# A change to a kernel

A Trainium2 kernel in raw Bass. Each change is traced through the code before it is run; then its result is given, and at the end why.

## The inputs

From the reference program:

~~~python
kernel_name = 'mk_decoder_preln_d1_seqx_r8_6a9439'
~~~

The reference program's inputs, by name, type and shape:

~~~text
x: float32 [4, 256, 128]
ctx_1024: float32 [4, 64, 128]
L0_attn_w_qkv: float32 [128, 384]
L0_attn_ln_w: float32 [128]
L0_attn_w_proj: float32 [128, 128]
L0_xattn_ln_gamma: float32 [128]
L0_xattn_ln_beta: float32 [128]
L0_xattn_w_q: float32 [128, 1024]
L0_xattn_w_kv: float32 [128, 2048]
L0_xattn_w_out: float32 [1024, 128]
L0_xattn_b_out: float32 [128]
L0_xattn_gate: float32 [1]
L0_ffn_router_w: float32 [16, 128]
L0_ffn_bias: float32 [16]
L0_ffn_gate_w: float32 [16, 128, 128]
L0_ffn_up_w: float32 [16, 128, 128]
L0_ffn_down_w: float32 [16, 128, 128]
L0_ffn_sh_gate_w: float32 [128, 256]
L0_ffn_sh_up_w: float32 [128, 256]
L0_ffn_sh_down_w: float32 [256, 128]
~~~

## The kernel

This version passes the check below. Parts that the changes do not touch are left out, as marked.

~~~python
from contextlib import ExitStack
import concourse.bass as bass
from concourse import mybir
F32 = mybir.dt.float32
F32R = mybir.dt.float32r
ALU = mybir.AluOpType
ACT = mybir.ActivationFunctionType
AX = mybir.AxisListType
P = 128
QUAD = 32
def decoder_layer(
    nc: bass.Bass,
# ... lines 13 to 33 left out
):
    B, T, D = x_in.shape
    NT = B * T // P
    TPB = T // P
    LS = 32
    HD = 8
    H1 = D // HD
# ... lines 41 to 43 left out
    VA = HR * (HD + 1)
    CTX = ctx_in.shape[1]
    INNER = w_q.shape[1]
    DH = 64
    H2 = INNER // DH
    NPAIR = H2 // 2
    E, _, F = gate_w.shape
    NSH = sh_gate_w.shape[1] // F
    NE = E + NSH
    NGRP = 4
    EPG = E // NGRP
    TOPK = 4
    CHUNK = 512
    NCH = B * T // CHUNK
    TPC = CHUNK // P
    RING = 4
# ... lines 60 to 62 left out
    assert D == P and F == P and CTX == 64 and HR == 4 and NR * QUAD == P and LS == QUAD
    with ExitStack() as ctx:
# ... lines 65 to 68 left out
        wide = ctx.enter_context(nc.psum_tensor("banks", [P, 8, 512], F32))
        bank = [wide[:, i, :] for i in range(8)]
        wqkv_sb = sb("wqkv_sb", [P, 3 * D])
        wproj_sb = sb("wproj_sb", [P, D])
        wq_sb = sb("wq_sb", [P, INNER])
        wkv_sb = sb("wkv_sb", [P, 2 * INNER])
        wout_sb = sb("wout_sb", [P, NPAIR, D])
# ... lines 76 to 78 left out
        row = sb("row", [1, D])
        rowb = sb("rowb", [P, E + 1])
        rw_sb = sb("rw_sb", [E, D])
        rwT = sb("rwT", [P, E])
        ctx_sb = sb("ctx_sb", [P, 2, D])
        gu_w = sb("gu_w", [P, RING, 2, F])
        gu_hi = sb("gu_hi", [P, RING, 2, F], F32R)
        gu_lo = sb("gu_lo", [P, RING, 2, F], F32R)
        dn_w = sb("dn_w", [P, NE, D])
# ... lines 88 to 94 left out
        x = sb("x", [P, NT, D])
# ... lines 96 to 100 left out
        xn2 = sb("xn2", [P, NT, D])
        xn3 = sb("xn3", [P, 2, D])
        act = sb("act", [P, 4, CHUNK])
        xn1 = act[:, 0:2, :].rearrange("p a (b d) -> p (a b) d", d=D)
        xnT = act[:, 2:4, :].rearrange("p a (b q) -> p (a b) q", q=2 * P)
        sq = sb("sq", [P, 2, 2, 2, D])
# ... lines 107 to 109 left out
        q_raw = sb("q_raw", [P, B, 2, D])
        kn = sb("kn", [P, B, 2, D])
# ... lines 112 to 122 left out
        wqT = sb("wqT", [P, NPAIR, D])
        kv_sb = sb("kv_sb", [P, NPAIR, 2, B * CTX])
        qk_fold = sb("qk_fold", [P, B, H2, CTX])
        vo_fold = sb("vo_fold", [P, NPAIR, B, D])
# ... lines 127 to 133 left out
        x3T = sb("x3T", [P, 2, P])
        x3hi = sb("x3hi", [P, NT * P], F32R)
        x3lo = sb("x3lo", [P, NT * P], F32R)
        eneg = sb("eneg", [P, NT, E])
        score = sb("score", [P, NT, E])
        biased = sb("biased", [P, NT, E])
        r_a = sb("r_a", [P, NT, E])
        r_b = sb("r_b", [P, NT, E])
        r_c = sb("r_c", [P, NT, E])
# ... lines 143 to 151 left out
        combine = sb("combine", [P, NT, E])
        zero_col = sb("zero_col", [P, 2])
        keep = sb("keep", [P, NT, E])
# ... lines 155 to 168 left out
        gu_l = [sem(f"gu_loaded{i}") for i in range(RING)]
        dn_l = sem("dn_loaded")
# ... lines 171 to 225 left out
        p2T_s = sem("p2_transposed")
        p2Tc_s = sem("p2T_copied")
        o2_s = sem("out2")
        res2_s = sem("residual2")
        wsplit_hi = sem("w_hi")
        wsplit_lo = sem("w_lo")
        x3T_s = sem("x3T_copied")
        x3hi_s = sem("x3hi")
        x3lo_s = sem("x3lo")
        lg_s = sem("logits")
        eneg_s = sem("exp_logits")
        route = sem("route_step")
        comb_s = sem("combine_ready")
        h_s = sem("h_done")
        u_s = sem("u_done")
        sil_s = sem("silu_done")
        g_s = sem("act_done")
        y_s = sem("down_done")
        acc_s = sem("accumulated")
        XA = [bank[n] for n in (0, 1, 6, 7)]
        XB = [bank[n] for n in (2, 3, 4, 5)]
        PV, P1T = bank[4], bank[5]
        FOLD = 6
# ... lines 249 to 261 stand in the diff
            0: ([("kv", 2)], [("kv", 3)]),
            1: ([("A", 0)], [("kv", 4)]),
            2: ([("kv", 5)], [("A", 1)]),
            3: ([("kv", 6)], [("A", 2)]),
            4: ([("kv", 7)], [("A", 3)]),
            5: ([("VW", 0)], []),
            6: ([("VW", 1)], [("x2", 0)]),
            7: ([("VW", 2)], [("x2", 1)]),
            8: ([("VW", 3)], [("x2", 2)]),
            9: ([("rw", 0)], []),
            10: ([("x2", 3)], []),
        }
        units = units_before + [u for i in sorted(units_at) for us in units_at[i] for u in us]
        unit_no = {u: n for n, u in enumerate(units)}
        STEPS = 2 * NT + 3
        def fold_banks(u):
            if u[0] == "ctx":
                return {7}
            if u[0] == "wq":
                return {4, 5}
            if u[0] == "kv":
                return {2 + u[1] if u[1] < 2 else FOLD + u[1] % 2}
            if u[0] in ("x2", "rw"):
# ... lines 285 to 293 left out
        def _(sp):
            xt = x_in.rearrange("b (n p) d -> b p n d", p=P)
            def load_expert(e, slot):
                ed = bass.ds(e, 1)
                sp.dma_start(gu_w[:, slot, 0, :], gate_w[ed].rearrange("e d f -> (e d) f")).then_inc(gu_l[slot], 16)
                sp.dma_start(gu_w[:, slot, 1, :], up_w[ed].rearrange("e d f -> (e d) f")).then_inc(gu_l[slot], 16)
# ... lines 300 to 307 left out
            sp.dma_start(rowb[:, E:E + 1], gate.partition_broadcast(P)).then_inc(rowb_l, 16)
            sp.dma_start(rowb[:, 0:E], router_bias.partition_broadcast(P)).then_inc(rowb_l, 16)
# ... lines 310 to 315 left out
            for n in range(NSH):
                sp.dma_start(gu_w[:, n, 0, :], sh_gate_w[:, n * F:(n + 1) * F]).then_inc(gu_l[n], 16)
                sp.dma_start(gu_w[:, n, 1, :], sh_up_w[:, n * F:(n + 1) * F]).then_inc(gu_l[n], 16)
            for e in range(RING - NSH):
                load_expert(e, NSH + e)
            sp.dma_start(dn_w[:, 0:NSH, :], sh_down_w.rearrange("(e f) d -> f e d", f=F)).then_inc(dn_l, 16)
            sp.dma_start(dn_w[:, NSH:NE, :], down_w.rearrange("e f d -> f e d")).then_inc(dn_l, 16)
            with sp.Fori(0, TURNS - 1) as it:
                for m in range(RING):
                    sp.wait_ge(wsplit_lo, it * RING + (m + 1))
                    load_expert(it * RING + (RING - NSH + m), m)
            for n in range(TURNS * RING, NE):
                sp.wait_ge(wsplit_lo, n - RING + 1)
                load_expert(n - NSH, n % RING)
            ot = out.rearrange("b (n p) d -> (b n) p d", p=P)
            for t in range(NT):
                sp.wait_ge(acc_s, NT * E + t + 1)
# ... lines 333 to 339 left out
        def _(pool):
            def norm_scale(n, t, scale, eps):
                pool.wait_ge(mv_s[n], t + 1)
                pool.tensor_scalar(ve[:, n, t, :], mv[:, n, t, 1:2], scale, eps, ALU.mult, ALU.add).then_inc(ve_s[n], 1)
# ... lines 344 to 376 left out
            def rms(p):
                pool.wait_ge(ss_s, p + 1)
                pool.tensor_scalar(ms[:, p, :], ss[:, p, :], 1.0 / D, RMS_EPS, ALU.mult, ALU.add).then_inc(ms_s, 1)
# ... lines 380 to 400 left out
            def split_weights(n, slot, turn):
                pool.wait_ge(gu_l[slot], turn * 32 + 32)
                pool.tensor_tensor(gu_hi[:, slot, :, :], gu_w[:, slot, :, :],
                                   zero_col[:, :].unsqueeze(2).to_broadcast([P, 2, F]), ALU.add).then_inc(wsplit_hi, 1)
                pool.wait_ge(wsplit_hi, n + 1)
                pool.tensor_tensor(gu_lo[:, slot, :, :], gu_w[:, slot, :, :], gu_hi[:, slot, :, :].bitcast(F32),
                                   ALU.subtract).then_inc(wsplit_lo, 1)
            norm_scale_pair(0)
            norm_scale_pair(1)
            norm_scale_pair(2)
            rms(0)
            norm_scale_pair(3)
            rms(1)
            causal_mask()
            rms(2)
            value_ones()
            rms(3)
            late_constants()
            for i in range(STEPS):
                if 2 <= i < NT + 2:
                    norm_scale(1, i - 2, 1.0 + LN_EPS, LN_EPS * LN_EPS)
                    norm_apply(1, i - 2, xn2[:, i - 2, :])
                if 3 <= i < 3 + RING:
                    split_weights(i - 3, i - 3, 0)
                if i == NT:
                    norm_p2(pool, 0)
                if NT + 3 <= i < 2 * NT + 3:
                    norm_scale(2, i - NT - 3, 1.0, LN_EPS)
                    norm_apply(2, i - NT - 3, xn3[:, (i - NT - 3) % 2, :])
                if NT + 2 <= i < 2 * NT:
                    norm_p2(pool, i - NT - 1)
# ... lines 432 to 438 stand in the diff
                split_weights(n, n % RING, n // RING)
        @block.scalar
        def _(sc):
            def copy_xnT(p):
                sc.wait_ge(xT_s[0], p + 1)
                sc.copy(xnT[:, p, :], XA[p][:, 0:2 * P]).then_inc(xnT_s, 1)
            def square(p):
                sc.wait_ge(qk_s, p + 1)
                if p >= 2:
                    sc.wait_ge(ss_s, p - 1)
                sc.activation(sq[:, p % 2, :, :, :].rearrange("p a n d -> p (a n d)"), XB[p], ACT.Square).then_inc(sq_s, 1)
            def copy_q(p):
                sc.copy(q_raw[:, p, :, :], XB[p].rearrange("p (a n d) -> p a n d", a=2, n=2)[:, :, 0, :]).then_inc(q_s, 1)
            def copy_qT(p):
                sc.wait_ge(qTp_s, p + 1)
                sc.copy(qT[:, p, :], XA[p][:, 0:2 * P]).then_inc(qT_s, 1)
            def copy_v(p):
                sc.wait_ge(v_s, p + 1)
                if p == 0:
                    sc.wait_ge(vbd_zero, 2)
                for h in range(HR):
                    hs = slice(QUAD * h, QUAD * (h + 1))
                    last = sc.copy(vbd[hs, 2 * p:2 * p + 2, :, :, h, 0:HD].rearrange("p t g r d -> p (t g r) d"),
                                   XA[p][hs, 2 * P:4 * P].rearrange("p (c d) -> p c d", d=HD))
                last.then_inc(vbd_s, 1)
            def gate_tanh():
                sc.wait_ge(rowb_l, 32)
                sc.activation(tgate[:, :], rowb[:, E:E + 1], ACT.Tanh).then_inc(tg_r, 1)
            def exp1(t):
# ... lines 468 to 470 left out
                sc.activation(p1[:, t % 2, :], s1[:, t % 2, :, :].rearrange("p r k -> p (r k)"),
                              ACT.Exp).then_inc(p1_s, 1)
# ... lines 473 to 482 left out
            def copy_fold(u):
                kind, j = u
# ... lines 485 to 487 left out
                if kind == "ctx":
                    sc.copy(ctxT[:, :, :].rearrange("p b s -> p (b s)"), bank[7][:, 0:B * CTX]).then_inc(f_copied, 1)
                elif kind == "wq":
                    sc.activation(wqT[:, :, :].rearrange("p j d -> p (j d)"),
                                  wide[:, 4:6, :].rearrange("p n s -> p (n s)"), ACT.Copy,
                                  scale=float(DH) ** -0.5).then_inc(f_copied, 1)
                elif kind == "kv":
                    sc.copy(kv_sb[:, j, :, :].rearrange("p m s -> p (m s)"),
                            bank[min(fold_banks(u))]).then_inc(f_copied, 1)
                elif kind == "A":
                    sc.copy(qk_fold[:, :, 4 * j:4 * j + 4, :].rearrange("p b n s -> p n b s"),
                            both.rearrange("p (n b s) -> p n b s", n=4, b=B)).then_inc(f_copied, 1)
                elif kind == "x2":
                    if j == 0:
                        sc.wait_ge(small_l, 32)
                    sc.activation(xn2T[:, j, :], T1[:, XN2COL:XN2COL + 2 * P], ACT.Identity, scale=gamma_col[:, :],
                                  bias=beta_col[:, :]).then_inc(f_copied, 1)
                elif kind == "rw":
                    sc.copy(rwT[:, :], T1[:, RWCOL:RWCOL + E]).then_inc(f_copied, 1)
                else:
                    if j == 0:
                        sc.wait_ge(tg_r, 1)
                    sc.activation(vo_fold[:, 2 * j:2 * j + 2, :, :].rearrange("p j b d -> p (j b d)"), both, ACT.Copy,
                                  scale=tgate[:, :]).then_inc(f_copied, 1)
            def exp2(t):
                p = p2[:, t % 4, :, :].rearrange("p h k -> p (h k)")
                sc.wait_ge(sub2_s, t + 1)
                sc.activation(p, p, ACT.Exp).then_inc(p2_s, 1)
            def copy_p2T(t):
                for n in range(2):
                    sc.wait_ge(p2T_s, 2 * t + n + 1)
                    if t >= 1:
                        sc.wait_ge(o2_s, t)
                    sc.copy(p2T[:, 4 * n:4 * n + 4, :].rearrange("p j q -> p (j q)"), PT2[n]).then_inc(p2Tc_s, 1)
            def silu(k, j):
                sc.wait_ge(h_s, k + 1)
                if j >= 2:
                    sc.wait_ge(g_s, k - 1)
                sc.activation(sil[:, j % 2, :], bank[2 * (j % 2)], ACT.Silu).then_inc(sil_s, 1)
            def copy_x3T(t):
                sc.wait_ge(xT_s[2], t + 1)
                if t >= 2:
                    sc.wait_ge(x3lo_s, t - 1)
                    sc.wait_ge(lg_s, t - 1)
# ... lines 532 to 540 stand in the diff
            sc.copy(vbd[:, NT // 2:NT, :, :, :, :].rearrange("p t g r h d -> p (t g r h d)"),
                    zero_col[:, 0:1].to_broadcast([P, NT // 2 * NG * NR * VA])).then_inc(vbd_zero, 1)
            copy_xnT(0)
            copy_fold(("ctx", 0))
            square(0)
            copy_xnT(1)
            copy_q(0)
            copy_fold(("wq", 0))
            square(1)
            copy_qT(0)
            copy_xnT(2)
            copy_q(1)
            copy_v(0)
            square(2)
            copy_q(2)
            copy_qT(1)
            copy_fold(("kv", 0))
            copy_xnT(3)
            copy_v(1)
            square(3)
            copy_q(3)
            copy_qT(2)
            copy_fold(("kv", 1))
            copy_v(2)
            copy_qT(3)
            copy_v(3)
            for i in range(NT):
                if i >= 1:
                    copy_p1T(i - 1)
                for u in units_of(i, 0):
                    copy_fold(u)
                exp1(i)
                for u in units_of(i, 1):
                    copy_fold(u)
                if i >= 1:
                    copy_yT(i - 1)
                if i == 2:
                    gate_tanh()
            copy_p1T(NT - 1)
            exp2(0)
            for u in units_of(NT, 0) + units_of(NT, 1):
                copy_fold(u)
            copy_yT(NT - 1)
            for i in range(NT + 1, STEPS):
                for u in units_of(i, 0):
# ... lines 586 to 601 stand in the diff
                    silu(it * TURN + j, j)
        @block.vector
        def _(dve):
            def norm_stats(n, t):
                dve.wait_ge((res1_s, res2_s)[n - 1], t + 1)
                dve.bn_stats(stats[:, n, t % 2, :], x[:, t, :]).then_inc(bn_s[n], 1)
                dve.wait_ge(bn_s[n], t + 1)
                dve.bn_aggr(mv[:, n, t, :], stats[:, n, t % 2, :]).then_inc(mv_s[n], 1)
            def norm_stats_pair(p):
                dve.wait_ge(x_in_s[p], 32 if p == 0 else 16)
                for t in (2 * p, 2 * p + 1):
                    dve.bn_stats(stats1[:, t, :], x[:, t, :]).then_inc(bn_s[0], 1)
                for t in (2 * p, 2 * p + 1):
                    dve.wait_ge(bn_s[0], t + 1)
                    dve.bn_aggr(mv[:, 0, t, :], stats1[:, t, :]).then_inc(mv_s[0], 1)
            def norm_apply_pair(p):
                dve.wait_ge(rstd_s[0], p + 1)
                for t in (2 * p, 2 * p + 1):
                    dve.tensor_scalar(xn1[:, t, :], x[:, t, :], mv[:, 0, t, 0:1], rstd[:, 0, t, :],
                                      ALU.subtract, ALU.mult).then_inc(xn_s[0], 1)
            def sum_squares(p):
                dve.wait_ge(sq_s, p + 1)
                dve.tensor_reduce(ss[:, p, :], sq[:, p % 2, :, :, :].rearrange("p a n d -> p (a n) d"), AX.X,
                                  ALU.add).then_inc(ss_s, 1)
# ... lines 626 to 635 left out
            def normalize_k(p):
                dve.wait_ge(rqk_s, p + 1)
                dve.wait_ge(q_s, p + 1)
                dve.tensor_tensor(kn[:, p, :, :], XB[p].rearrange("p (a n d) -> p a n d", a=2, n=2)[:, :, 1, :],
                                  rqk[:, p, :, 1:2].to_broadcast([P, 2, D]), ALU.mult).then_inc(kn_s, 1)
# ... lines 641 to 692 left out
            def softmax2_sum(t):
                dve.wait_ge(p2_s, t + 1)
                dve.tensor_reduce(sum2[:, t % 2, :], p2[:, t % 4, :, :], AX.X, ALU.add).then_inc(sum2_s, 1)
                dve.wait_ge(sum2_s, t + 1)
                if t >= 2:
                    dve.wait_ge(pn2_s, t - 1)
                dve.reciprocal(rs2[:, t % 2, :], sum2[:, t % 2, :]).then_inc(rs2_s, 1)
                if t == NT - 1:
                    dve.wait_ge(pn2_s, t)
                    norm_p2(dve, t)
            def residual2(t):
                dve.wait_ge(o2_s, t + 1)
                dve.wait_ge(xn_s[1], t + 1)
                dve.tensor_tensor(x[:, t, :], OUT2[:, 0:D], x[:, t, :], ALU.add).then_inc(res2_s, 1)
            def split_x3(t):
                dve.wait_ge(x3hi_s, t + 1)
                dve.tensor_tensor(x3lo[:, t * P:(t + 1) * P], x3T[:, t % 2, :],
                                  x3hi[:, t * P:(t + 1) * P].bitcast(F32), ALU.subtract).then_inc(x3lo_s, 1)
            step = [0]
            def then(ins):
                step[0] += 1
                ins.then_inc(route, 1)
                dve.wait_ge(route, step[0])
            def views(ts):
# ... lines 717 to 723 stand in the diff
                dve.wait_ge(rowb_l, 32)
                then(dve.tensor_scalar(r_a[:, ts, :], eneg[:, ts, :], 1.0, None, ALU.add))
                then(dve.reciprocal(score[:, ts, :], r_a[:, ts, :]))
                then(dve.tensor_tensor(biased[:, ts, :], score[:, ts, :],
                                       rowb[:, 0:E].unsqueeze(1).to_broadcast(ev), ALU.add))
                pairs = biased[:, ts, :].rearrange("p t (g a b) -> p (t g) a b", g=NGRP, a=2)
                hi = r_p[:, ts, :, :].rearrange("p t g a -> p (t g) a")
                lo = r_q[:, ts, :, :].rearrange("p t g a -> p (t g) a")
                dve.tensor_tensor(hi, pairs[:, :, :, 0], pairs[:, :, :, 1], ALU.max).then_inc(route, 1)
                step[0] += 1
                then(dve.tensor_tensor(lo, pairs[:, :, :, 0], pairs[:, :, :, 1], ALU.min))
                dve.tensor_tensor(gmax, r_p[:, ts, :, 0], r_p[:, ts, :, 1], ALU.max).then_inc(route, 1)
                dve.tensor_tensor(gmin, r_p[:, ts, :, 0], r_p[:, ts, :, 1], ALU.min).then_inc(route, 1)
                step[0] += 2
                then(dve.tensor_tensor(lmax, r_q[:, ts, :, 0], r_q[:, ts, :, 1], ALU.max))
                then(dve.tensor_tensor(lmax, lmax, gmin, ALU.max))
                then(dve.tensor_tensor(gs, gmax, lmax, ALU.add))
            def choose_groups(ts):
                gmax, gmin, lmax, gs, rank, gsel = views(ts)
                n_tiles = ts.stop - ts.start
                gg = [P, n_tiles, NGRP, NGRP]
                other = gs.unsqueeze(2).to_broadcast(gg)
                own = gs.unsqueeze(3).to_broadcast(gg)
                dve.tensor_tensor(cmp_b[:, ts, :, :], other, own, ALU.is_gt).then_inc(route, 1)
# ... lines 748 to 759 left out
            def choose_experts(ts):
                for t in range(ts.start, ts.stop):
                    dve.max(top8[:, t, :], r_a[:, t, :]).then_inc(route, 1)
                step[0] += ts.stop - ts.start
                dve.wait_ge(route, step[0])
                ev = [P, ts.stop - ts.start, E]
                least = top8[:, ts, TOPK - 1:TOPK].to_broadcast(ev)
                dve.tensor_tensor(r_b[:, ts, :], r_a[:, ts, :], least, ALU.is_gt).then_inc(route, 1)
                step[0] += 1
                then(dve.tensor_tensor(biased[:, ts, :], r_a[:, ts, :], least, ALU.is_equal))
                dve.tensor_reduce(need[:, ts], r_b[:, ts, :], AX.X, ALU.add).then_inc(route, 1)
                step[0] += 1
                then(dve.tensor_tensor_scan(r_c[:, ts, :].rearrange("p t e -> p (t e)"),
                                            keep[:, ts, :].rearrange("p t e -> p (t e)"),
                                            biased[:, ts, :].rearrange("p t e -> p (t e)"), 0.0, ALU.mult, ALU.add))
                then(dve.tensor_tensor(r_c[:, ts, :], r_c[:, ts, :], need[:, ts].unsqueeze(2).to_broadcast(ev),
                                       ALU.add))
            def expert_weights(ts):
                ev = [P, ts.stop - ts.start, E]
# ... lines 779 to 786 left out
                dve.tensor_tensor(combine[:, ts, :], r_b[:, ts, :], wsum[:, ts].unsqueeze(2).to_broadcast(ev),
                                  ALU.mult).then_inc(comb_s, 1)
            def multiply(k, j):
                dve.wait_ge(sil_s, k + 1)
                dve.wait_ge(u_s, k + 1)
                if j >= 4:
                    dve.wait_ge(y_s, k - 3)
                dve.tensor_tensor(act[:, j % 4, :], sil[:, j % 2, :], bank[2 * (j % 2) + 1], ALU.mult).then_inc(g_s, 1)
            parts = (group_scores, choose_groups, choose_experts, expert_weights)
            early, late = slice(0, NT - 3), slice(NT - 3, NT)
# ... lines 797 to 817 left out
            build_kbd(3)
            for i in range(NT):
                mask1(i)
                if i >= 2:
                    residual1(i - 2)
                max1_sub(i)
                if i >= 1:
                    norm_y(i - 1)
                if i >= 2:
                    norm_stats(1, i - 2)
            softmax2_max(0)
            residual1(NT - 2)
            norm_stats(1, NT - 2)
            softmax2_sum(0)
            norm_y(NT - 1)
            softmax2_max(1)
            residual1(NT - 1)
            norm_stats(1, NT - 1)
            for i in range(NT + 2, STEPS):
                if NT + 3 <= i:
                    residual2(i - NT - 3)
                    norm_stats(2, i - NT - 3)
                if i < 2 * NT:
# ... lines 841 to 887 stand in the diff
                    accumulate(it * TURN + (j - 2), j - 2, it * RING + ((j - 2) // NCH - NSH))
            for k in range(NK - TURN + LEAD - PEEL, NK):
                multiply(k, k)
                accumulate(k - 2, k - 2, (k - 2) // NCH - NSH)
            for k in range(NK - 2, NK):
                accumulate(k, k, k // NCH - NSH)
        @block.tensor
        def _(pe):
            def keep_busy(times):
                for _ in range(times):
                    pe.transpose(T1[:, 0:P], ident[:, :], ident[:, :])
            def transpose_xn1(p):
                pe.wait_ge(xn_s[0], 2 * (p + 1))
                if p == 3:
                    pe.wait_ge(f_copied, unit_no[("ctx", 0)] + 1)
                for a in range(2):
                    last = pe.transpose(XA[p][:, a * P:(a + 1) * P], xn1[:, 2 * p + a, :], ident[:, :])
                last.then_inc(xT_s[0], 1)
            def project_qk(p):
                if p == 0:
                    pe.wait_ge(wqkv_l, 16)
                pe.wait_ge(xnT_s, p + 1)
                if p == 2:
                    pe.wait_ge(f_copied, unit_no[("wq", 0)] + 1)
                for a in range(2):
                    last = pe.matmul(XB[p][:, 2 * a * D:2 * (a + 1) * D], xnT[:, p, a * P:(a + 1) * P],
                                     wqkv_sb[:, 0:2 * D], start=True, stop=True)
                last.then_inc(qk_s, 1)
            def transpose_q(p):
                pe.wait_ge(q_s, p + 1)
                for a in range(2):
                    last = pe.transpose(XA[p][:, a * P:(a + 1) * P], q_raw[:, p, a, :], ident[:, :])
                last.then_inc(qTp_s, 1)
            def project_v(p):
                pe.wait_ge(qT_s, p + 1)
                for a in range(2):
                    for h in range(HR):
                        wv = wqkv_sb[:, 2 * D:3 * D].rearrange("p (r h d) -> p r h d", r=NR, h=HR)[:, :, h, :]
                        for g in range(NG):
                            tok = slice(a * P + LS * g, a * P + LS * (g + 1))
                            last = pe.matmul(XA[p][QUAD * h:QUAD * (h + 1), 2 * P + tok.start:2 * P + tok.stop],
                                             xnT[:, p, tok], wv, start=True, stop=True)
                last.then_inc(v_s, 1)
            def transpose_k(p):
                pe.wait_ge(kn_s, p + 1)
                for a in range(2):
                    last = pe.transpose(XB[p][:, a * P:(a + 1) * P], kn[:, p, a, :], ident[:, :])
                last.then_inc(kTp_s, 1)
            def transpose_xn3(t):
                pe.wait_ge(xn_s[2], t + 1)
# ... lines 938 to 944 stand in the diff
                if t == 0:
                    pe.wait_ge(vbd_s, 2)
                    pe.wait_ge(kbd_s, 4)
                    pe.wait_ge(f_copied, unit_no[("kv", 1)] + 1)
                if t == 2 * (t // 2):
                    pe.wait_ge(qT_s, t // 2 + 1)
                    pe.wait_ge(kbd_s, t + 2)
                if t >= 1:
                    pe.wait_ge(sm1_s, t)
                for g in range(NG):
                    for r in range(NR):
                        rows = slice(QUAD * r, QUAD * (r + 1))
                        last = pe.matmul(wide[QUAD * g:QUAD * (g + 1), r, 0:P],
                                         qT[rows, p, a * P + LS * g:a * P + LS * (g + 1)],
                                         kbd[rows, t, g, :, :].rearrange("p h k -> p (h k)"), start=True, stop=True)
                last.then_inc(S1_s, 1)
            def transpose_p1(t):
                pe.wait_ge(p1_s, t + 1)
                if t == 0:
                    pe.wait_ge(kbd_s, NT)
                else:
                    pe.wait_ge(p1Tc_s, t)
                for r in range(NR):
                    last = pe.transpose(P1T[:, r * P:(r + 1) * P], p1[:, t % 2, r * P:(r + 1) * P], ident[:, :])
                last.then_inc(p1T_s, 1)
            def values1(t):
# ... lines 971 to 977 left out
                for r in range(NR):
                    for g in range(NG):
                        last = pe.matmul(PV[QUAD * g:QUAD * (g + 1), r * VA:(r + 1) * VA],
                                         p1T[:, t % 2, r, LS * g:LS * (g + 1)],
                                         vbd[:, t, g, r, :, :].rearrange("p h d -> p (h d)"), start=True, stop=True)
                last.then_inc(y1_s, 1)
# ... lines 984 to 992 left out
            def fold(u):
                kind, j = u
                if copies_before(u):
                    pe.wait_ge(f_copied, copies_before(u))
                if kind == "ctx":
                    pe.wait_ge(ctx_l, 16)
                    for m in range(2):
                        last = pe.transpose(bank[7][:, m * P:(m + 1) * P], ctx_sb[:, m, :], ident[:, :])
                elif kind == "wq":
                    pe.wait_ge(wq_l, 16)
                    for m in range(NPAIR):
                        last = pe.transpose(bank[4 + m // 4][:, (m % 4) * P:(m % 4 + 1) * P],
                                            wq_sb[:, m * P:(m + 1) * P], ident[:, :])
                elif kind == "kv":
# ... lines 1007 to 1011 left out
                    for m in range(2):
                        last = pe.matmul(bank[min(fold_banks(u))][:, m * B * CTX:(m + 1) * B * CTX],
                                         wkv_sb[:, m * INNER + j * P:m * INNER + (j + 1) * P],
                                         ctxT[:, :, :].rearrange("p b s -> p (b s)"), start=True, stop=True)
                elif kind == "x2":
                    pe.wait_ge(xn_s[1], 2 * (j + 1))
                    for a in range(2):
                        last = pe.transpose(T1[:, XN2COL + a * P:XN2COL + (a + 1) * P], xn2[:, 2 * j + a, :], ident[:, :])
                elif kind == "rw":
                    pe.wait_ge(rw_l, 16)
                    last = pe.transpose(T1[:, RWCOL:RWCOL + E], rw_sb[:, :], ident[0:E, 0:E])
                elif kind == "A":
                    for pair, h, col in ((2 * j, 0, 0), (2 * j, 1, 1), (2 * j + 1, 0, 1), (2 * j + 1, 1, 0)):
                        hs = slice(DH * h, DH * (h + 1))
                        last = pe.matmul(bank[FOLD + h][:, col * B * CTX:(col + 1) * B * CTX], wqT[hs, pair, :],
                                         kv_sb[hs, pair, 0, :], start=True, stop=True)
                else:
                    if j == 0:
# ... lines 1030 to 1032 left out
                        pe.matmul(bank[FOLD][0:CTX, :], ones_row[:, :],
                                  row[:, :].unsqueeze(1).to_broadcast([1, B, D]), start=True, stop=False)
                    for b in range(B):
                        bs = slice(b * CTX, (b + 1) * CTX)
                        for pair, h, c in ((2 * j, 0, 0), (2 * j, 1, 1), (2 * j + 1, 0, 1), (2 * j + 1, 1, 0)):
                            hs = slice(DH * h, DH * (h + 1))
                            biased_rows = j == 0 and h == 0 and c == 0
                            last = pe.matmul(bank[FOLD + h][CTX * c:CTX * (c + 1), b * D:(b + 1) * D],
                                             kv_sb[hs, pair, 1, bs], wout_sb[hs, pair, :],
                                             start=not biased_rows, stop=not biased_rows or b == B - 1)
                last.then_inc(f_ready, 1)
            def scores2(t):
# ... lines 1045 to 1052 left out
                for n in range(2):
                    last = pe.matmul(wide[:, 2 * (t % 2) + n, :], xn2T[:, t // 2, t % 2 * P:(t % 2 + 1) * P], fold_b[:, n * 512:(n + 1) * 512],
                                     start=True, stop=True)
                last.then_inc(S2_s, 1)
            def transpose_p2(t):
                pe.wait_ge(pn2_s, t + 1)
                if t == 0:
                    pe.wait_ge(res1_s, NT)
                    pe.wait_ge(f_copied, unit_no[("VW", NPAIR // 2 - 1)] + 1)
                if t >= 1:
                    pe.wait_ge(p2Tc_s, 2 * t)
                for n in range(2):
                    for j in range(4):
                        m = 2 * (4 * n + j)
                        last = pe.transpose(PT2[n][:, j * P:(j + 1) * P],
                                            p2[:, t % 4, m:m + 2, :].rearrange("p h k -> p (h k)"), ident[:, :])
                    last.then_inc(p2T_s, 1)
            def output2(t, half_no):
                b = t // TPB
                pe.wait_ge(p2Tc_s, 2 * t + half_no + 1)
                if half_no == 0 and t >= 1:
                    pe.wait_ge(res2_s, t)
                for j in range(half_no * NPAIR // 2, (half_no + 1) * NPAIR // 2):
                    last = pe.matmul(OUT2[:, 0:D], p2T[:, j, :], vo_fold[:, j, b, :],
                                     start=(j == 0), stop=(j == NPAIR - 1))
                if half_no == 1:
# ... lines 1079 to 1090 stand in the diff
                if j >= 2:
                    pe.wait_ge(g_s, k - 1)
                cols = slice(c * CHUNK, (c + 1) * CHUNK)
                h, u = bank[2 * (j % 2)], bank[2 * (j % 2) + 1]
                pe.matmul(h, gu_lo[:, slot, 0, :], x3hi[:, cols], start=True, stop=False)
                pe.matmul(h, gu_hi[:, slot, 0, :], x3lo[:, cols], start=False, stop=False)
                pe.matmul(h, gu_hi[:, slot, 0, :], x3hi[:, cols], start=False, stop=True).then_inc(h_s, 1)
# ... lines 1098 to 1103 stand in the diff
            fold(("ctx", 0))
            project_qk(0)
            transpose_xn1(1)
            fold(("wq", 0))
            project_qk(1)
            transpose_q(0)
            transpose_xn1(2)
            transpose_k(0)
            project_v(0)
            project_qk(2)
            transpose_q(1)
            fold(("kv", 0))
            transpose_xn1(3)
            transpose_k(1)
            project_v(1)
            project_qk(3)
            transpose_q(2)
            fold(("kv", 1))
            transpose_k(2)
            project_v(2)
            transpose_q(3)
            scores1(0)
            transpose_k(3)
# ... lines 1127 to 1144 left out
            transpose_p1(NT - 1)
            project_out(NT - 2)
            scores2(1)
            for u in units_of(NT, 0):
                fold(u)
            values1(NT - 1)
            for u in units_of(NT, 1):
                fold(u)
            transpose_y(NT - 1)
            project_out(NT - 1)
            for u in units_of(NT + 1, 0):
                fold(u)
            scores2(2)
            for i in range(NT + 2, STEPS):
                if i + 1 < 2 * NT:
                    scores2(i + 1 - NT)
                for u in units_of(i, 0):
                    fold(u)
                if i < 2 * NT + 2:
                    transpose_p2(i - NT - 2)
                if NT + 3 <= i:
                    transpose_xn3(i - NT - 3)
                if i < 2 * NT + 2:
                    output2(i - NT - 2, 0)
# ... lines 1169 to 1202 stand in the diff
                    down(it * TURN + (j - 2), j - 2, it * RING + (j - 2) // NCH)
            for k in range(NK - TURN + LEAD - PEEL, NK):
                gate_up(k, k, k // NCH)
                down(k - 2, k - 2, (k - 2) // NCH)
            for k in range(NK - 2, NK):
                down(k, k, k // NCH)
_INS = ["x", "ctx_1024", "L0_attn_w_qkv", "L0_attn_ln_w", "L0_attn_w_proj", "L0_xattn_ln_gamma", "L0_xattn_ln_beta",
        "L0_xattn_w_q", "L0_xattn_w_kv", "L0_xattn_w_out", "L0_xattn_b_out", "L0_xattn_gate", "L0_ffn_router_w",
        "L0_ffn_bias", "L0_ffn_gate_w", "L0_ffn_up_w", "L0_ffn_down_w", "L0_ffn_sh_gate_w", "L0_ffn_sh_up_w",
        "L0_ffn_sh_down_w"]
def kernel(**inputs):
    import numpy as _np
    import concourse.bacc as _bacc
    from concourse import mybir as _mybir
    from concourse.bass_utils import run_bass_kernel_spmd as _run
    nc = _bacc.Bacc("TRN2", target_bir_lowering=False, num_devices=1)
    arrays, args = {}, []
    for name in _INS:
        a = _np.ascontiguousarray(inputs[name])
        arrays[f"in_{name}_dram"] = a
        args.append(nc.dram_tensor(f"in_{name}_dram", a.shape, _mybir.dt.from_np(a.dtype), kind="ExternalInput").ap())
    out = nc.dram_tensor("out_dram", inputs["x"].shape, F32, kind="ExternalOutput").ap()
    decoder_layer(nc, *args, out)
    r = _run(nc, [arrays], core_ids=[0])
    return r.results[0]["out_dram"]
~~~

## The check

Each version is built for the chip and then run in the instruction-level simulator with its race detector on. The run must end, and the outputs must be finite and agree with the reference within bounds. A version can fail by a data race, a semaphore race, a deadlock, NaN or inf, wrong values, a read of memory that it has not written, or a refusal by the build. The simulator fills memory that was never written with NaN and refuses most reads of bytes that still belong to an earlier tile. The race detector takes semaphore waits and drains, with what follows from them, as order. Queue order serves between TensorE's matmuls and transposes, except in the row-tile case below; on another engine it does not order a compute instruction's write after an earlier compute instruction's read, whatever the distance. It also counts as data races, when nothing orders them, two engines on one PSUM bank and 32-partition quadrant, reads included; two matmuls from different row tiles of one tiling mode into one bank and quadrant; and two Pool instructions in which different Q7 cores both read or both write the same 16 partitions, the cores being counted from each operand's start partition. A wait on an engine's compute instruction covers its earlier compute instructions. Most reads of SBUF or PSUM bytes last written under another tensor's name are refused, padding included.

## Change 1, to the kernel above

~~~diff
--- before.py
+++ after.py
@@ -249,13 +249,15 @@
         OUT2 = bank[4]
         PT2 = [bank[5], bank[6]]
         T1 = bank[7]
-        XN2COL, X3COL, LGCOL, RWCOL = 0, 2 * P, 3 * P, 3 * P + E
+        XN2COL, X3COL, LGCOL, RWCOL = 0, 2 * P, 3 * P, 3 * P
         YTCOL, PROJCOL = NR * VA, NR * VA + P
+        FIRST = [("sh", 0, 0), ("sh", 1, 0), ("ex", 0, 0), ("sh", 0, 1), ("sh", 1, 1), ("ex", 0, 1)]
         NK = NE * NCH
         PEEL = NSH * NCH
         TURN = RING * NCH
         TURNS = E // RING
         LEAD = PEEL + TURN // 2
+        SHARED = NSH * NCH
         ACC_LAG = PEEL * TPC - NT + (NCH - 1) * TPC
         units_before = [("ctx", 0), ("wq", 0), ("kv", 0), ("kv", 1)]
         units_at = {
@@ -432,7 +434,7 @@
             with pool.Fori(0, TURNS - 1) as it:
                 for m in range(RING):
                     n = it * RING + (RING + m)
-                    pool.wait_ge(u_s, it * TURN + max(NCH * (m + 1), NSH + 1))
+                    pool.wait_ge(u_s, it * TURN + (4, 5, 6, 8)[m])
                     split_weights(n, m, it + 1)
             for n in range(TURNS * RING, NE):
                 pool.wait_ge(u_s, NCH * (n - RING + 1))
@@ -532,9 +534,11 @@
                 sc.copy(x3T[:, t % 2, :], T1[:, X3COL:X3COL + P]).then_inc(x3T_s, 1)
                 sc.wait_ge(x3T_s, t + 1)
                 sc.copy(x3hi[:, t * P:(t + 1) * P], x3T[:, t % 2, :]).then_inc(x3hi_s, 1)
-            def exp_logits(t):
-                sc.wait_ge(lg_s, t + 1)
-                sc.activation(eneg[:, t, :], T1[:, LGCOL:LGCOL + E], ACT.Exp, scale=-1.0).then_inc(eneg_s, 1)
+            early, late = slice(0, NT - 3), slice(NT - 3, NT)
+            def exp_logits(ts):
+                sc.wait_ge(lg_s, ts.stop)
+                sc.activation(eneg[:, ts, :].rearrange("p t e -> p (t e)"), T1[:, LGCOL + ts.start * E:LGCOL + ts.stop * E],
+                              ACT.Exp, scale=-1.0).then_inc(eneg_s, 1)
             sc.dma_start(x[:, 1, :], x_in.rearrange("b (n p) d -> b p n d", p=P)[0][:, 1, :]).then_inc(x_in_s[0], 16)
             sc.dma_start(lnw_col[:, :], ln_w.rearrange("(p o) -> p o", o=1)).then_inc(lnw_l, 16)
             sc.wait_ge(zeroed, 1)
@@ -586,16 +590,20 @@
                     copy_fold(u)
                 if NT + 2 <= i < 2 * NT + 2:
                     copy_p2T(i - NT - 2)
-                if i == STEPS - 1:
-                    silu(0, 0)
-                    silu(1, 1)
                 if NT + 3 <= i:
                     copy_x3T(i - NT - 3)
                 if i < 2 * NT:
                     exp2(i - NT)
-                if NT + 3 <= i:
-                    exp_logits(i - NT - 3)
-            for k in range(2, PEEL):
+                if i == 2 * NT - 1:
+                    exp_logits(early)
+                if i == 2 * NT:
+                    silu(0, 0)
+                    silu(1, 1)
+                if i == 2 * NT + 1:
+                    silu(2, 2)
+            silu(3, 3)
+            exp_logits(late)
+            for k in range(4, PEEL):
                 silu(k, k)
             with sc.Fori(0, TURNS) as it:
                 for j in range(PEEL, PEEL + TURN):
@@ -717,7 +725,7 @@
                 return (r_g[:, n, ts, :] for n in range(6))
             by_group = "p t (g a) -> p t g a"
             def group_scores(ts):
-                dve.wait_ge(eneg_s, ts.stop)
+                dve.wait_ge(eneg_s, 1 if ts.start == 0 else 2)
                 gmax, gmin, lmax, gs, rank, gsel = views(ts)
                 ev = [P, ts.stop - ts.start, E]
                 dve.wait_ge(late_r, 2)
@@ -841,47 +849,49 @@
                     softmax2_max(i - NT)
                 if i < 2 * NT + 1:
                     softmax2_sum(i - NT - 1)
+                if i == 2 * NT + 1:
+                    multiply(0, 0)
+                if NT + 3 <= i:
+                    split_x3(i - NT - 3)
                 if i == 2 * NT:
                     dve.wait_ge(zeroed, 7)
                     group_scores(early)
                 if i == 2 * NT + 1:
+                    multiply(1, 1)
                     choose_groups(early)
-                if i == STEPS - 1:
-                    multiply(0, 0)
-                if NT + 3 <= i:
-                    split_x3(i - NT - 3)
-                if i == 2 * NT + 1:
-                    choose_experts(early)
-            multiply(1, 1)
+            multiply(2, 2)
             def add_shared(c):
-                dve.wait_ge(y_s, (c + 1) * NSH)
-                dve.tensor_tensor(x[:, c * TPC:(c + 1) * TPC, :].rearrange("p t d -> p (t d)"), bank[4 + c],
+                dve.wait_ge(y_s, NSH if c == 0 else NSH + 1 + NSH)
+                dve.tensor_tensor(x[:, c * TPC:(c + 1) * TPC, :].rearrange("p t d -> p (t d)"), bank[5 + 2 * c],
                                   x[:, c * TPC:(c + 1) * TPC, :].rearrange("p t d -> p (t d)"),
                                   ALU.add).then_inc(acc_s, TPC)
             def accumulate(k, j, e):
-                c = j % NCH
+                c = FIRST[j][2] if j < len(FIRST) else j % NCH
+                no = 6 if j == 2 else 4 + (j + 3) % 4
                 dve.wait_ge(y_s, k + 1)
-                dve.wait_ge(acc_s, k * TPC - ACC_LAG)
+                dve.wait_ge(acc_s, {2: TPC, 5: 3 * TPC}.get(j, k * TPC - ACC_LAG))
                 for m in range(TPC):
                     t = c * TPC + m
-                    dve.scalar_tensor_tensor(out=x[:, t, :], in0=bank[4 + (j + 2) % 4][:, m * D:(m + 1) * D],
+                    dve.scalar_tensor_tensor(out=x[:, t, :], in0=bank[no][:, m * D:(m + 1) * D],
                                              scalar=combine[:, t, bass.ds(e, 1)], in1=x[:, t, :],
                                              op0=ALU.mult, op1=ALU.add).then_inc(acc_s, 1)
+            choose_experts(early)
+            multiply(3, 3)
             expert_weights(early)
-            multiply(2, 2)
+            dve.wait_ge(comb_s, 1)
+            add_shared(0)
+            multiply(4, 4)
+            accumulate(2, 2, 0)
             group_scores(late)
-            multiply(3, 3)
+            multiply(5, 5)
             choose_groups(late)
-            multiply(4, 4)
             choose_experts(late)
-            multiply(5, 5)
+            add_shared(1)
+            multiply(6, 6)
             expert_weights(late)
             dve.wait_ge(comb_s, 2)
-            for c in range(NCH):
-                add_shared(c)
-            for k in range(PEEL + 2, LEAD):
-                multiply(k, k)
-                accumulate(k - 2, k - 2, (k - 2) // NCH - NSH)
+            multiply(7, 7)
+            accumulate(5, 5, 0)
             with dve.Fori(0, TURNS - 1) as it:
                 for j in range(LEAD, LEAD + TURN):
                     multiply(it * TURN + j, j)
@@ -938,7 +948,9 @@
                 if t == 0:
                     pe.wait_ge(f_copied, len(units))
                 else:
-                    pe.wait_ge(eneg_s, t)
+                    pe.wait_ge(x3T_s, t)
+                if t == NT - 3:
+                    pe.wait_ge(eneg_s, 1)
                 pe.transpose(T1[:, X3COL:X3COL + P], xn3[:, t % 2, :], ident[:, :]).then_inc(xT_s[2], 1)
             def scores1(t):
                 p, a = t // 2, t % 2
@@ -1079,12 +1091,15 @@
                     last.then_inc(o2_s, 1)
             def logits(t):
                 pe.wait_ge(x3T_s, t + 1)
-                pe.matmul(T1[:, LGCOL:LGCOL + E], x3T[:, t % 2, :], rwT[:, :], start=True, stop=True).then_inc(lg_s, 1)
+                pe.matmul(T1[:, LGCOL + t * E:LGCOL + (t + 1) * E], x3T[:, t % 2, :], rwT[:, :], start=True, stop=True).then_inc(lg_s, 1)
             def gate_up(k, j, n):
-                c = j // NSH if j < PEEL else j % NCH
-                slot = j % NSH if j < PEEL else (j // NCH) % RING
+                if j < len(FIRST):
+                    kind, e, c = FIRST[j]
+                    slot = e if kind == "sh" else NSH + e
+                else:
+                    c, slot = j % NCH, (j // NCH) % RING
                 pe.wait_ge(wsplit_lo, n + 1)
-                if j == 0 or j == NSH:
+                if j == 0 or j == 3:
                     pe.wait_ge(x3lo_s, TPC * (c + 1))
                 if j < 2:
                     pe.wait_ge(sub2_s, NT - 1 + j)
@@ -1098,6 +1113,23 @@
                 pe.matmul(u, gu_lo[:, slot, 1, :], x3hi[:, cols], start=True, stop=False)
                 pe.matmul(u, gu_hi[:, slot, 1, :], x3lo[:, cols], start=False, stop=False)
                 pe.matmul(u, gu_hi[:, slot, 1, :], x3hi[:, cols], start=False, stop=True).then_inc(u_s, 1)
+            def down_first(k):
+                kind, e, c = FIRST[k]
+                pe.wait_ge(g_s, k + 1)
+                if k == 0:
+                    pe.wait_ge(dn_l, 32)
+                    pe.wait_ge(p2Tc_s, 2 * NT)
+                if k == 3:
+                    pe.wait_ge(eneg_s, 2)
+                if k == 5:
+                    pe.wait_ge(res2_s, NT)
+                no = {0: 5, 1: 5, 2: 6, 3: 7, 4: 7, 5: 4}[k]
+                for m in range(TPC):
+                    last = pe.matmul(bank[no][:, m * D:(m + 1) * D], act[:, k % 4, m * P:(m + 1) * P],
+                                     dn_w[:, e if kind == "sh" else NSH + e, :],
+                                     start=kind == "ex" or (e == 0 and m == 0),
+                                     stop=kind == "ex" or (e == NSH - 1 and m == TPC - 1))
+                last.then_inc(y_s, 1)
             pe.wait_ge(ident_r, 1)
             keep_busy(14)
             transpose_xn1(0)
@@ -1169,34 +1201,31 @@
                     output2(i - NT - 2, 1)
                 if NT + 3 <= i:
                     logits(i - NT - 3)
-                if i >= 2 * NT and i < 2 * NT + 2:
-                    gate_up(i - 2 * NT, i - 2 * NT, i - 2 * NT)
-            def down_shared(k):
-                n, c = k % NSH, k // NSH
-                pe.wait_ge(g_s, k + 1)
-                if k == 0:
-                    pe.wait_ge(dn_l, 32)
-                    pe.wait_ge(eneg_s, NT)
-                    pe.wait_ge(res2_s, NT)
-                for m in range(TPC):
-                    last = pe.matmul(bank[4 + c][:, m * D:(m + 1) * D], act[:, k, m * P:(m + 1) * P], dn_w[:, n, :],
-                                     start=(n == 0 and m == 0), stop=(n == NSH - 1 and m == TPC - 1))
-                last.then_inc(y_s, 1)
+                if i == 2 * NT - 2:
+                    gate_up(0, 0, 0)
+                if i == 2 * NT - 1:
+                    gate_up(1, 1, 1)
+                if i == 2 * NT + 1:
+                    gate_up(2, 2, NSH)
+                    down_first(0)
+                    down_first(1)
+                    down_first(2)
             def down(k, j, n):
                 pe.wait_ge(g_s, k + 1)
                 if j >= PEEL + 2:
                     pe.wait_ge(acc_s, k * TPC - ACC_LAG - 2 * TPC)
                 for m in range(TPC):
-                    last = pe.matmul(bank[4 + (j + 2) % 4][:, m * D:(m + 1) * D], act[:, j % 4, m * P:(m + 1) * P],
+                    last = pe.matmul(bank[4 + (j + 3) % 4][:, m * D:(m + 1) * D], act[:, j % 4, m * P:(m + 1) * P],
                                      dn_w[:, bass.ds(n, 1), :].rearrange("p o d -> p (o d)"), start=True, stop=True)
                 last.then_inc(y_s, 1)
-            for k in range(LEAD):
-                if k >= 2:
-                    gate_up(k, k, k % NSH if k < PEEL else k // NCH)
-                if 2 <= k < PEEL + 2:
-                    down_shared(k - 2)
-                if k >= PEEL + 2:
-                    down(k - 2, k - 2, (k - 2) // NCH)
+            for k in range(3, LEAD):
+                if k < len(FIRST):
+                    kind, e, c = FIRST[k]
+                    gate_up(k, k, e if kind == "sh" else NSH + e)
+                else:
+                    gate_up(k, k, k // NCH)
+                if 3 <= k - 2 < len(FIRST):
+                    down_first(k - 2)
             with pe.Fori(0, TURNS - 1) as it:
                 for j in range(LEAD, LEAD + TURN):
                     gate_up(it * TURN + j, j, it * RING + j // NCH)
~~~

### Trace

1. Hunks in order.
- RWCOL moves to 3P; FIRST and SHARED are added.
- Pool loop: the u_s wait becomes (4,5,6,8)[m].
- exp_logits takes a tile range and increments eneg_s twice in total.
- ScalarE: silu(0..3) move earlier; exp_logits(early) at i=2NT-1, late after silu(3).
- group_scores waits on eneg_s 1 or 2.
- VectorE: multiplies move earlier; add_shared reads banks 5 and 7; accumulate uses bank 6 or 4+(j+3)%4, with new acc_s waits.
- transpose_xn3 waits on x3T_s t, and on eneg_s 1 at t=NT-3.
- logits writes column LGCOL+t*E of T1 (bank 7).
- gate_up takes slot and chunk from FIRST; x3lo_s waits at j=0 and 3.
- down_first replaces down_shared, banks 5,5,6,7,7,4.
- PE: gate_up(0,1,2) and down_first(0..2) enter the step loop; down uses (j+3)%4.

2. Constants. xn1 holds 2*512/128 = 8 tiles, so NT=8, NCH=2, TPC=4, STEPS=19. NGRP=4 with a=2 and pairs gives E=16. FIRST names two shared experts: NSH=2, NE=18, NK=36, PEEL=4, TURN=8, TURNS=4, LEAD=8. ACC_LAG=16-8+4=12. Logits span columns 384 to 512 of T1, inside the bank. early is tiles 0..4, late 5..7. At step i the PE handles xn3 tile i-11, p2 tile i-10, scores2(i-7).

3. gate_up(0) at PE i=14: can its waits be met? x3lo_s>=4 needs split_x3(3), VectorE i=14, which needs copy_x3T(3), ScalarE i=14, which needs transpose_xn3(3), issued earlier in PE i=14. sub2_s>=7 needs softmax2_max(6), VectorE i=14, ahead of split_x3(3); scores2(6) came at PE i=13. It writes banks 0,1; scores2(7), issued earlier in i=14, uses banks 2,3, and tile 6's reader is covered by sub2_s>=7. gate_up(1) at i=15 waits sub2_s>=8, softmax2_max(7) at VectorE i=15, which depends only on PE i=14 work.

4. Early logits against later PE writes to bank 7. exp_logits(early) sits at ScalarE i=15 and waits lg_s>=5, logits(4) at PE i=15. The next PE write to T1 is transpose_xn3(5), i=16, with `if t == NT - 3: pe.wait_ge(eneg_s, 1)`. Met in order. For other t, transpose_xn3(t) waits x3T_s>=t, logits(t) waits x3T_s>=t+1, and copy_x3T(t) waits xT_s[2]>=t+1, a PE increment later than logits(t-1). Bank 7 alternates cleanly between PE and ScalarE.

5. PE i=17. Order: transpose_p2(7), transpose_xn3(6), output2(7,0), output2(7,1), logits(6), gate_up(2), down_first(0,1,2).
gate_up(2) waits g_s>=1: multiply(0), VectorE i=17, after residual2(6) (o2_s>=7, PE i=16). silu(0) is at ScalarE i=16. down_first(1) waits g_s>=2: multiply(1) follows split_x3(6), which needs copy_x3T(6) at ScalarE i=17, needing transpose_xn3(6), already issued. down_first(0) writes bank 5 = PT2[0] after `pe.wait_ge(p2Tc_s, 2 * NT)`, so the last ScalarE copy is done; bank 6 likewise.

6. down_first(2) waits g_s>=3, at the end of PE i=17. multiply(2,2) stands after the VectorE loop, so behind VectorE i=18: residual2(7), norm_stats(2,7), split_x3(7). split_x3(7) has `dve.wait_ge(x3hi_s, t + 1)`, x3hi_s>=8. That increment comes from copy_x3T(7), ScalarE i=18, which has `sc.wait_ge(xT_s[2], t + 1)`, xT_s[2]>=8. That comes from transpose_xn3(7), issued at PE i=18. Is PE i=18 behind down_first(2)? The diff places `down_first(2)` under `if i == 2 * NT + 1:`, i=17, inside the loop, so yes.

7. Checking each link against the printed lines. VectorE new text in the loop: `if NT + 3 <= i: split_x3(i - NT - 3)` has no upper bound; the loop is `range(NT + 2, STEPS)`, last i=18, tile 18-11=7. `multiply(2, 2)` is indented 12 spaces, the level of the `for`, so it follows the loop. multiply is the only g_s incrementer: multiply(0) and multiply(1) give 2, the third is multiply(2). PE: `if NT + 3 <= i: transpose_xn3(i - NT - 3)` gives tile 6 at i=17 and tile 7 at i=18. xT_s[2] is incremented once per transpose_xn3, so it stands at 7 while the PE blocks in down_first(2), whose `pe.wait_ge(g_s, k + 1)` is 3. The cycle:
- PE waits g_s>=3 (has 2);
- VectorE waits x3hi_s>=8 (has 7) ahead of multiply(2);
- ScalarE waits xT_s[2]>=8 (has 7) ahead of the x3hi copy;
- PE has not issued transpose_xn3(7).
Each wait blocks the stream behind it, and no other engine increments these semaphores. The cycle holds on every schedule.

8. Is a race met before the hang? The instructions that run are those up to PE down_first(1), ScalarE silu(2) at i=17, VectorE norm_stats(2,7).
- multiply(0) writes act[:,0], aliasing xn1, under the same tensor name; the PE's xn1 reads precede h_s, which it waits on through sil_s. act[:,1] likewise.
- gate_up(2) rewrites banks 0,1 after g_s>=1; multiply(0) waited sil_s>=1, so silu(0)'s read of bank 0 is covered.
- silu(2) writes sil[:,0] after g_s>=1.
- group_scores(early) at VectorE i=16 reads eneg[:,0:5] after eneg_s>=1.
- logits(0) overwrites columns 384..400 where the rw transpose lay; transpose_xn3(0) waited f_copied>=len(units) first.
- gate_up(2) uses slot 2 with wsplit_lo>=3; Pool splits slots 0..3 at its i=3..6.
- residual2(7) reads bank 4 while down_first writes bank 5: different banks.
- down_first(0) m=0 has start=True and m=1..3 write fresh columns with bits cleared. The Trainium skill, page "PSUM — Partial Sum Buffer", states that start clears the bank's bits and later matmuls overwrite where clear; down_first(1) then adds.
- The waits of scores2, norm_p2 and choose_groups are partly left out; the hunks do not alter them.
None of these shows an unordered pair.

9. Pool at the hang. It issues norm_apply(2,7) after mv_s[2]>=8, then enters the loop waiting u_s>=4, with u_s at 3. It stalls behind the PE; SP stalls on wsplit_lo>=5.

10. Remaining places, never reached. Slot 0 is last used by k=3, slot 1 by k=4, slot 2 by k=5, slot 3 by k=7, matching (4,5,6,8). acc_s: add_shared(0) 4, accumulate(2) 8, add_shared(1) 12, accumulate(5) 16. accumulate(6) waits 24-12=12. down(6) writes bank 4+9%4=5 waiting acc_s>=24-12-8=4, covering add_shared(0); down(7) bank 6 waits 8; down(8) bank 7 waits 12; down(9) bank 4 waits 16. The exp_logits(late) read of bank 7 is guarded by eneg_s>=2 in down_first(3). These counts agree.

11. Weighing. The cycle of steps 6 and 7 rests on printed lines only and is certain on every schedule. Step 8 found no race in what executes ahead of it, though a few unprinted waits remain unchecked. The build has no new illegal operand: ScalarE reads PSUM as fp32, shapes [P,80] and [P,48] match. The forecast is a deadlock at down_first(2), waiting for g_s>=3.

Verdict before the run: it deadlocks (chance of passing: 2 in 100).

### Result

The version deadlocked.

~~~text
DeadlockException: Deadlock detected!
simulate(): machine quiescent with 22 timeline(s) still parked — deadlock:
  Core 0: ACT waits for PE, PE waits for DVE, DVE waits for ACT.
  The program has branches, so an instruction said to be still to come may never run.
  Core 0: ACT is stuck at I-737 (EventSemaphore, just before kernel.py:534): xT2 (Sem151) is 7 and must be >= 8. PE I-2761 (Matmult, kernel.py:954) would add 1, but comes 5 instructions after I-2755, where PE is stuck.
  Core 0: PE is stuck at I-2755 (Matmult, kernel.py:1128): act_done (Sem205) is 2 and must be >= 3. DVE I-1224 (TensorTensor, kernel.py:802) would add 1, but comes 2 instructions after I-1221, where DVE is stuck; 17 more instructions would add to it.
  Core 0: DVE is stuck at I-1221 (TensorTensor, kernel.py:717): x3hi (Sem196) is 7 and must be >= 8. ACT I-740 (TensorCopy, kernel.py:536) would add 1, but comes 2 instructions after I-737, where ACT is stuck.
  Core 0: PL is stuck at I-3121 (FusedRegOps, just before kernel.py:405): u_done (Sem203) is 3 and must be >= 4
~~~

## Trying a fix

Steps 6 and 7 found this cycle: PE has act_done 2 of 3 in `down_first(2)`, DVE x3hi 7 of 8, ACT xT2 7 of 8. A repair must issue `transpose_xn3(7)` first; moving `down_first(2)` into the lagged loop does so and keeps the other early work.

~~~diff
--- before.py
+++ after.py
@@ -1210,5 +1210,4 @@
                     down_first(0)
                     down_first(1)
-                    down_first(2)
             def down(k, j, n):
                 pe.wait_ge(g_s, k + 1)
@@ -1225,5 +1224,5 @@
                 else:
                     gate_up(k, k, k // NCH)
-                if 3 <= k - 2 < len(FIRST):
+                if 2 <= k - 2 < len(FIRST):
                     down_first(k - 2)
             with pe.Fori(0, TURNS - 1) as it:
~~~

PE now issues `transpose_xn3(7)`, `gate_up(3)` and `gate_up(4)` before `down_first(2)`, so the x3T copy, `split_x3(7)` and `multiply(2, 2)` can run. The y_s order stays 0 to 5; `add_shared(0)` needs 2, `multiply(4, 4)` 1 and `accumulate(2, 2, 0)` 3, all reachable. Step 10's acc_s counts, 4, 8, 12 and 16, still guard banks 5, 6, 7 and 4. The remaining risk is a race in the tail that the hang hid. Chance of passing: 88 in 100.

The patched version passed the check.

The pass confirms that no wait cycle remains: `down_first(2)` now follows `transpose_xn3(7)`. The patch cures the fault, though the patched version was not run on a chip. It gives up that expert product's place in the step loop and holds it also behind `gate_up(3)` and `gate_up(4)`; the end of the i=18 trip would have been enough. The try's "A repair must issue `transpose_xn3(7)` first" is too strict: placing `multiply(2, 2)` after `multiply(1, 1)` and ahead of `split_x3(7)` on VectorE would also break the cycle, since it needs only `gate_up(2)` and `silu(2, 2)`, which do not wait for tile 7. The placement at the end of the i=18 trip was not run. The try's "all reachable" also rests on the left-out lines of `choose_groups` and `expert_weights`, which neither the change nor the patch alters. The change's other hunks ran only together, so none is proven alone.

## Why change 1 failed

The rule comes from the code and the message: a wait holds everything behind it on its engine, so no increment that the wait needs may depend on work queued behind that wait.

Before the change `multiply(2, 2)` also followed the VectorE loop, but every `down_shared` followed the TensorE loop, after the last transpose.

A chip would hang too: the Trainium skill, page "Debugging Trainium Hangs", names an unsatisfiable set of semaphore waits as a cause of hangs.

The trace in hindsight. Steps 6 and 7 decided it, and step 9 foresaw the Pool stall.

Step 1 is wrong in one detail: `gate_up(0)` and `gate_up(1)` do not enter the step loop, since they already stood in it at i=16 and 17 and only move to i=14 and 15.

Step 8 left the waits of scores2, norm_p2 and choose_groups partly unchecked, and the first run reported no race ahead of the hang. The patched version keeps the counts of step 10, and the check accepted them. The trace named no second fault, and the run showed none.

To carry over. When an instruction with a semaphore wait is moved earlier in an engine's stream, find the instruction that gives the needed count, list its own waits and those queued ahead of it on its engine, and follow them back to see whether any needs work that the first engine issues after the moved wait. The last loop trips, where code inside and after the loop meet, need real indices.
